# A change to a kernel

A Trainium2 kernel in Tile for eight cores. Each change is traced through the code before it is run; then its result is given, and at the end why.

## The inputs

From the reference program:

~~~python
kernel_name = 'mk_flamingo_gated_d1_seqx_r4_7540d6'
~~~

The reference program's inputs, by name, type and shape, before any split over the cores:

~~~text
x: bfloat16 [64, 128, 512]
ctx_512: bfloat16 [64, 128, 128]
g_xattn: bfloat16 [1]
g_ffn: bfloat16 [1]
L0_ffn_Wr: bfloat16 [512, 32]
L0_ffn_Wg: bfloat16 [32, 512, 352]
L0_ffn_Wu: bfloat16 [32, 512, 352]
L0_ffn_Wd: bfloat16 [32, 352, 512]
L0_ffn_Wsg: bfloat16 [512, 1408]
L0_ffn_Wsu: bfloat16 [512, 1408]
L0_ffn_Wsd: bfloat16 [1408, 512]
L0_ffn_Wse: bfloat16 [512, 1]
~~~

## The kernel

This version passes the check below. Parts that the changes do not touch are left out, as marked.

~~~python
import numpy as np
import concourse.bass as bass
import concourse.tile as tile
from concourse import mybir
BF = mybir.dt.bfloat16
F32 = mybir.dt.float32
ALU = mybir.AluOpType
ACTF = mybir.ActivationFunctionType
AX = mybir.AxisListType
ENG = mybir.EngineType
CORES = ("core_a", "core_b", "hbm")
NT = 8
EPS = 1e-5
BLOCKS = [[1, 2], [0, 3], [4, 5], [6], [7]]
# ... lines 15 to 20 stand in the diff
        "L0_ffn_Wu": (CORES, None, None),
        "L0_ffn_Wd": (CORES, None, None),
    }
def _consts():
# ... lines 25 to 34 left out
class Op:
    def __init__(self, n, eng, dur, fn, deps, prio, acq, rel, lat):
        self.n, self.eng, self.dur, self.fn, self.deps, self.prio = n, eng, dur, fn, deps, prio
        self.acq, self.rel, self.lat, self.end = acq, rel, lat, None
class Sched:
    def __init__(self, pools):
        self.pools = {k: [0.0] * n for k, n in pools.items()}
        self.ops, self.slot = [], {}
    def add(self, eng, dur, fn, deps=(), prio=0.0, acq=(), rel=(), lat=0.0):
        op = Op(len(self.ops), eng, dur, fn, [d for d in deps if d is not None], prio, list(acq), list(rel), lat)
        self.ops.append(op)
        return op
    def run(self):
        holds, ends = {}, {}
        for op in self.ops:
            for k in op.rel:
                holds[k] = holds.get(k, 0) + 1
        free, todo, order = {}, list(self.ops), []
        while todo:
            best = None
            per = {}
            for op in todo:
                if any(d.end is None for d in op.deps):
                    continue
                t = free.get(op.eng, 0.0)
                for d in op.deps:
# ... lines 61 to 63 left out
                for key, names in op.acq:
                    c = [(self.pools[p][i], p, i) for p in names for i in range(len(self.pools[p]))
                         if self.pools[p][i] is not None and (p, i) not in need.values()]
# ... lines 67 to 95 left out
def kernel(tc: tile.TileContext, ins: dict, outs: list) -> None:
# ... lines 97 to 100 left out
    GROUP = [list(range(8))]
    from contextlib import ExitStack
    with ExitStack() as es:
        P1 = es.enter_context(tc.tile_pool(name="p1", bufs=1))
        PS = es.enter_context(tc.tile_pool(name="ps", bufs=1, space=bass.MemoryType.PSUM))
        pid_s = nc.sync.partition_id()
        pid_v = nc.vector.partition_id()
        xs = P1.tile([128, NT, 512], BF, name="xs")
        cx = P1.tile([128, NT, 128], BF, name="cx")
# ... lines 110 to 114 left out
        nc.sync.dma_start(xs[:, 1:2], xr[:, 1:2])
        nc.sync.dma_start(cx[:, 2:8], cr[:, 2:8])
        nc.sync.dma_start(cx[:, 0:1], cr[:, 0:1])
        nc.sync.dma_start(xs[:, 2:3], xr[:, 2:3])
        cf = P1.tile([128, 452], F32, name="cf")
        nc.scalar.dma_start(cf[:], table[:, :])
        gx = P1.tile([128, 2], BF, name="gx")
        nc.scalar.dma_start(gx[:, 0:1], ins["g_xattn"][:].partition_broadcast(128))
        nc.scalar.dma_start(gx[:, 1:2], ins["g_ffn"][:].partition_broadcast(128))
        wr = P1.tile([128, 4, 33], BF, name="wr")
        nc.scalar.dma_start(wr[:, :, 0:32], ins["L0_ffn_Wr"][:, :].rearrange("(c p) e -> p c e", p=128))
        nc.scalar.dma_start(wr[:, :, 32:33], ins["L0_ffn_Wse"][:, :].rearrange("(c p) e -> p c e", p=128))
        wsg = P1.tile([128, 4, 1408], BF, name="wsg")
        wsu = P1.tile([128, 4, 1408], BF, name="wsu")
        wsd = P1.tile([128, 11, 512], BF, name="wsd")
# ... lines 130 to 134 left out
        nc.sync.dma_start(wsd[:], ins["L0_ffn_Wsd"][:, :].rearrange("(c p) h -> p c h", p=128))
        nc.sync.dma_start(xs[:, 3:4], xr[:, 3:4])
        weg = P1.tile([128, 4, 4, 352], BF, name="weg")
        weu = P1.tile([128, 4, 4, 352], BF, name="weu")
        wed = P1.tile([128, 4, 3, 512], BF, name="wed")
        for e in range(4):
            if e == 1:
                nc.sync.dma_start(xs[:, 4:5], xr[:, 4:5])
                nc.sync.dma_start(xs[:, 0:1], xr[:, 0:1])
            if e == 3:
                nc.sync.dma_start(xs[:, 5:8], xr[:, 5:8])
# ... lines 146 to 149 left out
        ident = P1.tile([128, 128], BF, name="ident")
        nc.vector.tensor_copy(ident[:], cf[:, 0:128])
        tri = P1.tile([128, 128], BF, name="tri")
        nc.gpsimd.tensor_copy(tri[:], cf[:, 128:256])
        ones = P1.tile([128, 128], BF, name="ones")
# ... lines 155 to 161 left out
        va = P1.tile([128, NT, 8, 17], BF, name="va")
        nc.gpsimd.memset(va[:, :, :, 16:17], 1.0)
        okk = P1.tile([128, NT, 8, 1], F32, name="okk")
        okm = P1.tile([128, 1], F32, name="okm")
        xz = P1.tile([128, 512], F32, name="xz")
        h0 = P1.tile([128, 578], BF, name="h0")
# ... lines 168 to 179 stand in the diff
        def builder(sd, weights, arrive, cc):
            st = {}
            def ps(key, shape, dt=F32):
                p, i = sd.slot[key]
                t = PS.tile(shape, dt, name="bank", tag=f"b{BANK[p] + i}")
                st[key] = t
                return t
            def sb(key, shape, dt=BF):
                p, i = sd.slot[key]
                t = P1.tile(shape, dt, name=p, tag=f"{p}_{i}")
                st[key] = t
                return t
            def keys(lo, hi, pool, tag, prio):
                js, n = slice(lo, hi), hi - lo
                c4 = cx[:, js].rearrange("t j (k d) -> t j k d", d=16)
                eng = nc.gpsimd if pool else nc.vector
                def f1():
                    st["sq", lo] = P1.tile([128, n, 8, 16], F32, name="sq", tag=tag)
                    eng.tensor_tensor(st["sq", lo][:], c4, c4, op=ALU.mult)
                def f2():
                    n2 = P1.tile([128, n, 8], F32, name=f"n2{lo}")
                    nc.vector.tensor_reduce(n2[:], st["sq", lo][:], axis=AX.X, op=ALU.add)
                    nc.vector.tensor_scalar(okk[:, js].rearrange("t j k o -> t j (k o)"), n2[:], 200.0, None, op0=ALU.is_le)
                o = sd.add("POOL" if pool else "DVE", 0.33 * n if pool else 0.2 * n, f1, [arrive["cx", lo]], prio)
# ... lines 204 to 216 stand in the diff
                    nc.gpsimd.tensor_tensor(rs, rs, nhalf, op=ALU.pow)
                def f3():
# ... lines 219 to 228 stand in the diff
                okd, vad = kdep
# ... lines 230 to 236 stand in the diff
                    ov["lo"], ov["hl"] = o3[:, 0], o3[:, 1].rearrange("p (c t) -> p c t", c=4)
                    ov["qt"] = o3[:, 2:4].rearrange("p n (c t) -> p n c t", c=4)
                def fkr():
                    kr = sb(K("kr"), [128, 8, 4, 16])
                    src = cx[:, j].rearrange("t (k d) -> t k d", d=16).unsqueeze(2).broadcast_to([128, 8, 4, 16])
                    if slow:
                        nc.gpsimd.tensor_copy(kr[:], src)
# ... lines 244 to 257 stand in the diff
                def ftk():
                    sb(K("kt"), [128, 2, 4, 128])
                    kp = ps(K("ktp"), [128, 4, 128], BF)
# ... lines 261 to 267 stand in the diff
                    if not z:
                        ov["qt"] = sb(K("qt"), [128, 1, 4, 128])[:]
                    qp = ps(K("qtp"), [128, nq, 4, 128], BF)
# ... lines 271 to 277 stand in the diff
                    def fsc(g=g):
                        sp = [ps(K("s", g, i), [128, 4, 128]) for i in range(4)]
                        for cc_ in range(2):
                            for par in range(2):
                                for n in range(nq):
                                    for i in range(4):
                                        r = slice(32 * i, 32 * i + 32)
                                        k_, q_ = st[K("kt")][r, par, 2 * g + cc_], ov["qt"][r, n, 2 * g + cc_]
                                        if slow:
# ... lines 287 to 293 stand in the diff
                        acq = [(K("e", g), ["e"])] if i == 0 else []
                        def first(g=g, i=i):
                            if i == 0:
                                sb(K("e", g), [128, 4, 4, 128])
                        eb = lambda i=i: ov["ef"][:, i % 2].rearrange("p (h t) -> p h t", h=4)
                        if slow:
                            def fex(g=g, i=i, first=first, eb=eb):
                                first()
# ... lines 302 to 306 left out
                                eh = P1.tile([128, 2, 4, 128], BF, name="eh", tag="a_0")
                                nc.vector.tensor_copy(eh[:, 0], eb())
                                nc.vector.tensor_tensor(eh[:, 1], eb(), eh[:, 0], op=ALU.subtract)
                                etp = PS.tile([128, 2, 4, 128], BF, name="etp", tag="b4")
                                for n in range(2):
                                    for h4 in range(4):
                                        nc.tensor.transpose(etp[:, n, h4], eh[:, n, h4], ident[:])
                                nc.scalar.copy(st[K("e", g)][:, i], etp[:, 0])
                                nc.scalar.copy(ov["elo"][:, g, i], etp[:, 1])
                            exs.append(sd.add("DVE", 4.0, fex, [osc] + exs[-1:], prio, acq=acq, rel=[K("s", g, i)]))
                        else:
                            def fex(g=g, i=i, first=first, eb=eb):
                                first()
                                nc.scalar.activation(st[K("e", g)][:, i], st[K("s", g, i)][:], ACTF.Exp)
                                if z:
                                    nc.scalar.activation(eb(), st[K("s", g, i)][:], ACTF.Exp)
# ... lines 323 to 329 stand in the diff
                                           lambda g=g, i=i, eb=eb, on=on: (nc.vector if on else nc.gpsimd).tensor_tensor(
                                               ov["elo"][:, g, i], eb(), st[K("e", g)][:, i], op=ALU.subtract), [o], prio)
                                prevz.append(o)
                            exs.append(o)
                    def fav(g=g):
                        av = ps(K("av", g), [128, 16, 17])
                        for i in range(4):
                            for cc_ in range(2):
                                for par in range(2):
                                    hd = 8 * cc_ + 2 * i + par
# ... lines 340 to 346 stand in the diff
                        nc.vector.reciprocal(rc[:], av[:, :, 16:17])
                        rc2 = P1.tile([128, 16, 1], F32, name="rc2")
# ... lines 349 to 366 stand in the diff
                    blk, pos = 0, 0
                hs = hT[blk][:, :, 128 * pos:128 * pos + 128]
                def fth():
# ... lines 370 to 376 stand in the diff
                    ol2 = sd.add("DVE", 0.6, lambda: nc.vector.tensor_tensor(ov["lo"], ov["nf"][:], hv(), op=ALU.subtract), [oh], prio)
                    def ftl():
                        hp = ps(K("hlp"), [128, 4, 128], BF)
                        for c in range(4):
                            nc.tensor.transpose(hp[:, c], ov["lo"][:, 128 * c:128 * c + 128], ident[:])
                    otl = sd.add("PE", 0.3, ftl, [ol2], prio, acq=[(K("hlp"), ["m"])])
                    ohl = sd.add("DVE", 0.33, lambda: nc.vector.tensor_copy(ov["hl"], st[K("hlp")][:]), [otl], prio, rel=[K("hlp")])
                def fzp():
                    zp = ps(K("zp"), [128, 33])
                    if z:
                        for n, hh in enumerate((hs, ov["hl"])):
                            for c in range(4):
                                nc.tensor.matmul(zp[:], hh[:, c], wr[:, c], start=n + c == 0, stop=n + c == 4)
# ... lines 390 to 396 stand in the diff
                ozs = sd.add("DVE", 0.13, lambda: nc.vector.tensor_scalar(sgg[:, j:j + 1], thp[:, j:j + 1], 1.0, tgq[:, 0:1], op0=ALU.add, op1=ALU.mult), [ozt], prio)
                orw = None
                if z:
                    def fr1():
                        lg = P1.tile([128, 32], F32, name="lg")
                        nc.vector.tensor_copy(lg[:], st[K("zp")][:, 0:32])
                        t8 = P1.tile([128, 8], F32, name="t8")
                        nc.vector.max(t8[:], lg[:])
                        nm = P1.tile([128, 1], F32, name="nm")
                        nc.vector.tensor_scalar(nm[:], t8[:, 0:1], -1.0, None, op0=ALU.mult)
                        st["rt"] = (lg, t8, nm)
                    def fr2():
                        lg, t8, nm = st["rt"]
                        pe = P1.tile([128, 32], F32, name="pe")
                        nc.scalar.activation(pe[:], lg[:], ACTF.Exp, bias=nm[:])
                        st["pe"] = pe
                    def fr3():
                        lg, t8, nm = st["rt"]
# ... lines 415 to 422 left out
                        if not slow:
                            nc.vector.tensor_reduce(okm[:], okk[:].rearrange("t j k o -> t (j k o)"), axis=AX.X, op=ALU.min)
                            nc.vector.tensor_scalar(h0[:, 576:577], okm[:], -1.0, 1.0, op0=ALU.mult, op1=ALU.add)
                            nc.vector.memset(h0[:, 577:578], 0.0)
# ... lines 427 to 433 stand in the diff
                    y = st[yk]
                    if j in DIRECT:
                        cc.remote_dma_broadcast_einops(ev[:, :, cs], y[:, cs], remote_sem=sem, repeat="R p f -> S p R f")
                        cc.wait_inc(sem, 16, acquire=[ev[:, :, cs]])
                    else:
                        cc.remote_dma_broadcast_einops(ev[:, :, :], y[:], remote_sem=sem, repeat="R p f -> S R p f")
                        cc.wait_inc(sem, 16, acquire=[ev[:, :, :]])
# ... lines 441 to 446 left out
                o = sd.add("POOL", 1.3, fbc, [dep], prio, lat=0.4)
                o = sd.add("DMA", 2.9 * part, nop, [o], prio, rel=[yk], lat=0.5)
                o = sd.add("SP", 0.1, fst, [o], prio, lat=1.5)
                sd.add("DMA", (2.9 if j in DIRECT else 6.2) * part, nop, [o], prio, lat=1.5)
            def ffn(b, js, deps, gates, sems, prio, hold=(0,), gpool=("g",)):
                n = 128 * len(js)
                B = lambda *a: a + (b, js[0])
                outs_a = []
                for f in range(11):
                    def fgu(f=f):
                        gu = ps(B("gu", f), [128, 2, 256])
# ... lines 458 to 486 stand in the diff
                held = {}
                for q, j in enumerate(js):
                    parts = 2 if j in SPLIT and j not in hold else 1
                    yk = ("y", j)
                    for k in range(parts):
                        cs = slice(512 // parts * k, 512 // parts * (k + 1))
                        def fdp(q=q, cs=cs, k=k, parts=parts):
# ... lines 494 to 500 stand in the diff
                                [o, gates[q]], prio, rel=[B("dp", q, k)])
                        else:
                            def fy(q=q, cs=cs, k=k, j=j, yk=yk):
                                if k == 0:
                                    sb(yk, [128, 512])
                                nc.vector.scalar_tensor_tensor(st[yk][:, cs], st[B("dp", q, k)][:], sgg[:, j:j + 1], xs[:, j, cs], op0=ALU.mult, op1=ALU.add)
                            o = sd.add("DVE", 0.62 / parts, fy, [o, gates[q], last], prio - 50, acq=[(yk, ["y"])] if k == 0 else [], rel=[B("dp", q, k)])
                            last = o
                            emit(j, yk, cs, sems.pop(0), o, prio - 50)
                    last = None
                return held
            def moe(sems, dep, held, prio, prev=None, j=0):
                def fg():
                    cc.remote_dma_broadcast_einops(g0[:], h0[:], remote_sem=sems[0], repeat="R p f -> S p R f")
                    cc.wait_inc(sems[0], 16, acquire=[g0[:]])
                og = sd.add("POOL", 1.3, fg, [dep], prio, lat=0.4)
                og = sd.add("DMA", 3.3, nop, [og], prio, lat=0.8)
                T = {}
                def tile_(name, shape, dt=BF, tag=None):
                    T[name] = P1.tile(shape, dt, name=name, tag=tag or name)
                    return T[name]
                def f1():
                    mo, wo, cu = tile_("mo", [128, 8, 4]), tile_("wo", [128, 8, 4]), tile_("cu", [128, 8, 4])
# ... lines 524 to 528 left out
                o1 = sd.add("DVE", 1.6, f1, [og], prio)
                def f2():
                    pp = ps(("pp",), [128, 8, 4])
                    nc.tensor.matmul(pp[:].rearrange("p i e -> p (i e)"), tri[:], T["mo"][:].rearrange("p i e -> p (i e)"), start=True, stop=False)
                    nc.tensor.matmul(pp[:].rearrange("p i e -> p (i e)"), ones[:], T["cu"][:].rearrange("p i e -> p (i e)"), start=False, stop=True)
                o2 = sd.add("PE", 0.1, f2, [o1], prio, acq=[(("pp",), ["m"])])
                def f3():
                    qs = tile_("qs", [128, 32, 1], F32)
                    qs3 = qs[:].rearrange("p (i e) o -> p i (e o)", e=4)
                    nc.vector.scalar_tensor_tensor(qs3, T["mo"][:], -2048.0, st[("pp",)][:], op0=ALU.mult, op1=ALU.add)
                    if prev is not None:
                        po = tile_("po", [128, 1, 4], F32)
                        nc.vector.tensor_copy(po[:, 0], prev[:, bass.ds(pid_v * 4, 4)])
                        nc.vector.tensor_tensor(qs3, qs3, po[:].broadcast_to([128, 8, 4]), op=ALU.add)
                    tile_("dm", [128, 32, 64], BF, "ov2")
                o3 = sd.add("DVE", 0.15, f3, [o2], prio, rel=[("pp",)])
                dms = []
                for k in range(4):
                    def f4(k=k):
                        nc.vector.tensor_tensor(T["dm"][:, 8 * k:8 * k + 8], T["qs"][:, 8 * k:8 * k + 8].broadcast_to([128, 8, 64]),
                                                cf[:, 384:448].unsqueeze(1).broadcast_to([128, 8, 64]), op=ALU.is_equal)
                    dms.append(sd.add("DVE", 0.6, f4, [o3], prio))
                dmv = lambda: T["dm"][:].rearrange("t (i e) p -> t i (e p)", e=4)
                def fcp():
                    cp = ps(("cp",), [128, 33])
# ... lines 554 to 580 left out
                def fws():
                    ws = tile_("ws", [128, 2], F32)
# ... lines 583 to 586 left out
                o = sd.add("PE", 0.6, fwp, dms, prio + 0.5, acq=[(("wp",), ["m"])])
                ows = sd.add("DVE", 0.5, fws, [o], prio + 0.5, rel=[("wp",)])
                dts = []
                for hf in range(2):
                    def fdt(hf=hf):
                        if hf == 0:
                            tile_("dt", [128, 2, 8, 128], BF, "ov1")
                        tp = ps(("tp", hf), [128, 8, 128], BF)
                        for i in range(8):
                            nc.tensor.transpose(tp[:, i], dmv()[:, i, 128 * hf:128 * hf + 128], ident[:])
                    o = sd.add("PE", 0.6, fdt, dms + dts[-1:], prio + 0.6, acq=[(("tp", hf), ["m"])])
                    dts.append(sd.add("ACT", 0.9, lambda hf=hf: nc.scalar.copy(T["dt"][:, hf], st[("tp", hf)][:]), [o], prio + 0.6, rel=[("tp", hf)]))
                eas = []
                for e in range(4):
                    def feg(e=e):
                        xe = T["xy"][:, 0:1024].rearrange("p (c s) -> p c s", c=4)
                        if e == 0:
                            tile_("ea", [128, 4, 3, 64], BF, "ov4")
                        gp = ps(("gp", e), [128, 2, 3, 64])
                        for k, w in enumerate((weg, weu)):
# ... lines 607 to 611 left out
                    def fet(e=e):
                        et = tile_(f"et{e % 2}", [128, 3, 64])
                        for m, fs in PARTS:
                            nc.scalar.activation(et[0:m, fs], st[("gp", e)][0:m, 0, fs], ACTF.Tanh, scale=0.5)
                    def fep(e=e):
                        ep, et, gp = tile_(f"ep{e % 2}", [128, 3, 64]), T[f"et{e % 2}"], st[("gp", e)]
                        for m, fs in PARTS:
                            nc.vector.scalar_tensor_tensor(ep[0:m, fs], et[0:m, fs], 1.0, gp[0:m, 0, fs], op0=ALU.add, op1=ALU.mult)
                            nc.vector.tensor_tensor(T["ea"][0:m, e, fs], ep[0:m, fs], gp[0:m, 1, fs], op=ALU.mult)
                    o = sd.add("PE", 1.0, feg, xes + [arrive["we"]], prio + 0.1 * e, acq=[(("gp", e), ["m"])])
                    o = sd.add("ACT", 0.3, fet, [o] + eas[-2:-1], prio + 0.1 * e)
                    eas.append(sd.add("DVE", 0.75, fep, [o], prio + 0.1 * e, rel=[("gp", e)]))
                yes = []
                for hf in range(2):
                    def fye(hf=hf):
                        yp = ps(("yp", hf), [128, 512])
                        for q in range(2):
                            for f in range(3):
                                m = 128 if f < 2 else 96
                                nc.tensor.matmul(yp[64 * q:64 * q + 64], T["ea"][0:m, 2 * hf + q, f], wed[0:m, 2 * hf + q, f], start=f == 0, stop=f == 2)
                    o = sd.add("PE", 1.6, fye, eas, prio, acq=[(("yp", hf), ["m"])])
                    yes.append(sd.add("DVE", 0.6, lambda hf=hf: nc.vector.tensor_scalar(
                        T["xy"][:, 1024 + 512 * hf:1536 + 512 * hf], st[("yp", hf)][:], T["ws"][:, hf:hf + 1], None, op0=ALU.mult), [o, ows], prio, rel=[("yp", hf)]))
# ... lines 635 to 666 stand in the diff
        def at(sd, t):
            o = sd.add("X%g" % t, t, lambda: None)
            return o
        def unfilled(dst):
            mn = P1.tile([128, 1], F32, name="mn")
            nc.vector.tensor_reduce(mn[:], cnt[:, 0:32], axis=AX.X, op=ALU.min)
            fl = P1.tile([128, 1], F32, name="fl")
# ... lines 674 to 680 stand in the diff
                arrive["x", j] = at(sd, t)
# ... lines 682 to 707 stand in the diff
        print("estimate", max(o.end for o in sd.ops))
        gi = P1.tile([128, 2], mybir.dt.int32, name="gi")
        unfilled(gi[:, 0:1])
        flag = nc.values_load(gi[0:1, 0:1], min_val=0, max_val=2048)
        with tc.If(flag > 0):
            for j in range(NT):
                if j == 0:
                    nc.vector.tensor_copy(gi[:, 1:2], cnt[:, 32:33])
                else:
                    unfilled(gi[:, 1:2])
                go = nc.values_load(gi[0:1, 1:2], min_val=0, max_val=2048)
                with tc.If(go > 0):
# ... lines 720 to 726 stand in the diff
                        keys, attn, ffn, moe = builder(sd, None, arrive, c2)
                        r = attn(j, 0.0, (None, None), slow=True)
                        hd = ffn(0, [j], [r[0]], [r[1]], [], 10.0, hold=(j,))
                        moe(c2.sems[0:3], r[2], hd[j], 5.0, prev=cnt, j=j)
                        for op in sd.run():
                            op.fn()
~~~

## The check

Each version is built for the chip and then run in the instruction-level simulator with its race detector on. The run must end, and the outputs must be finite and agree with the reference within bounds. A version can fail by a data race, a semaphore race, a deadlock, NaN or inf, wrong values, a read of memory that it has not written, or a refusal by the build. The simulator fills memory that was never written with NaN and refuses most reads of bytes that still belong to an earlier tile. Tile gives a tile its slot at its first write; tiles of one tag take their slots in the order in which the code first writes them, while other ready work may be reordered; a deadlock over slots is found when the kernel is built. The race detector takes semaphore waits and drains, with what follows from them, as order. Queue order serves between TensorE's matmuls and transposes, except in the row-tile case below; on another engine it does not order a compute instruction's write after an earlier compute instruction's read, whatever the distance. It also counts as data races, when nothing orders them, two engines on one PSUM bank and 32-partition quadrant, reads included; two matmuls from different row tiles of one tiling mode into one bank and quadrant; and two Pool instructions in which different Q7 cores both read or both write the same 16 partitions, the cores being counted from each operand's start partition. A wait on an engine's compute instruction covers its earlier compute instructions. Most reads of SBUF or PSUM bytes last written under another tensor's name are refused, padding included.

## Change 1, to the kernel above

~~~diff
--- before.py
+++ after.py
@@ -15,6 +15,12 @@
 DIRECT = (0, 5, 6, 7)
 SPLIT = (7,)
 HOP = 0.2
+ATT = [1, 2, 0, 3, 4, 5, 6, 7]
+TUNE = {
+    "att": [0.0, 10.0, 20.0, 30.0, 40.0, 50.0, 60.0, 70.0], "ffn": [35.0, 55.0, 75.0, 85.0, 90.0],
+    "kr": 0.0, "ln1": 0.0, "tr": 0.0, "sc": 0.0, "ex": 0.0, "av": 0.5, "nm": 0.0, "ln2": 0.0, "th": 0.0, "zp": 2.0,
+    "fa": -100.0, "dp": 0.2, "moe": -60.0, "op": 0.0,
+}
 def input_shard_spec():
     return {
         "L0_ffn_Wg": (CORES, None, None),
@@ -168,12 +174,13 @@
         hT = [P1.tile([128, 4, 128 * len(js)], BF, name=f"hT{b}") for b, js in enumerate(BLOCKS)]
         sgg = P1.tile([128, NT], F32, name="sgg")
         g0 = P1.tile([128, 8, 578], BF, name="g0")
-        rt = P1.tile([128, 8, 512], BF, name="rt")
+        rt = P1.tile([128, 512], BF, name="rt")
         cnt = P1.tile([128, 33], F32, name="cnt")
         every = [P1.tile([128, 8, 512], BF, name=f"every{j}") if j in DIRECT else
                  nc.dram_tensor(f"gath{j}", [8, 128, 512], BF) for j in range(NT)]
         thp = P1.tile([128, NT], F32, name="thp")
         nop = lambda: None
+        pt = P1.tile([128, 8, 512], BF, name="pt")
         pools = {"s": 4, "g": 2, "m": 2, "kr": 2, "xn": 2, "kt": 2, "qt": 2, "e": 2, "tm": 2, "h": 2, "t": 3, "u": 3,
                  "p": 2, "a": 2, "y": 3}
         BANK = {"s": 0, "g": 4, "m": 6}
@@ -204,13 +211,23 @@
                 o = sd.add("DVE", 0.15 + 0.17 * n, f2, [o], prio)
                 v = sd.add("POOL", 0.1 + 0.13 * n, lambda: nc.gpsimd.tensor_copy(va[:, js, :, 0:16], c4), [arrive["cx", lo]], prio + 2)
                 return o, v
-            def layernorm(tag, src, dsts, deps, prio, acq=(), dur=0.33, pool=False):
+            def layernorm(tag, src, dsts, deps, prio, acq=(), dur=0.33, pool=False, halves=None):
+                def f0():
+                    b8 = st["b8", tag] = P1.tile([128, 14], F32, name=f"b8{tag}")
+                    nc.vector.bn_stats(b8[:, 0:6], src[:, 0:256])
                 def f1():
-                    b8 = P1.tile([128, 8], F32, name=f"b8{tag}")
-                    mv, rs = b8[:, 6:8], b8[:, 0:1]
+                    if halves is None:
+                        b8 = P1.tile([128, 14], F32, name=f"b8{tag}")
+                    else:
+                        b8 = st["b8", tag]
+                    mv, rs = b8[:, 12:14], b8[:, 0:1]
                     st["ln", tag] = (mv, rs)
-                    nc.vector.bn_stats(b8[:, 0:6], src)
-                    nc.vector.bn_aggr(mv, b8[:, 0:6])
+                    if halves is None:
+                        nc.vector.bn_stats(b8[:, 0:6], src)
+                        nc.vector.bn_aggr(mv, b8[:, 0:6])
+                    else:
+                        nc.vector.bn_stats(b8[:, 6:12], src[:, 256:512])
+                        nc.vector.bn_aggr(mv, b8[:, 0:12].rearrange("p (n s) -> p n s", n=2))
                     nc.vector.tensor_scalar(rs, mv[:, 1:2], EPS, None, op0=ALU.add)
                 def f2():
                     mv, rs = st["ln", tag]
@@ -219,10 +236,14 @@
                     mv, rs = st["ln", tag]
                     for dst in dsts():
                         (nc.gpsimd if pool else nc.vector).tensor_scalar(dst, src, mv[:, 0:1], rs, op0=ALU.subtract, op1=ALU.mult)
-                o = sd.add("DVE", 0.95, f1, deps, prio)
+                if halves is None:
+                    o = sd.add("DVE", 0.95, f1, deps, prio)
+                else:
+                    o = sd.add("DVE", 0.34, f0, [halves[0]], prio)
+                    o = sd.add("DVE", 0.68, f1, [o, halves[1]], prio)
                 o = sd.add("POOL", 0.51, f2, [o], prio)
                 return sd.add("POOL" if pool else "DVE", 0.75 if pool else dur, f3, [o], prio, acq=acq)
-            def attn(j, prio, kdep, z=False, slow=False):
+            def attn(j, prio, kdep, z=False, slow=False, after=None):
                 z = z or slow
                 lead = j == 1 and not slow
                 nq = 2 if z else 1
@@ -230,7 +251,7 @@
                 K = lambda *a: a + (j,)
                 ov = {}
                 def zt():
-                    ov["elo"] = P1.tile([128, 2, 4, 4, 128], BF, name="elo_all", tag="ov0")
+                    ov["elo"] = pt[:].rearrange("p (g i) (h s) -> p g i h s", g=2, h=4)
                     ov["nf"] = P1.tile([128, 512], F32, name="nf", tag="ov1")
                     ov["ef"] = P1.tile([128, 2, 512], F32, name="ef", tag="ov2")
                     o3 = P1.tile([128, 4, 512], BF, name="o3", tag="ov3")
@@ -244,14 +265,14 @@
                     else:
                         (nc.vector if lead else nc.gpsimd).tensor_tensor(
                             kr[:], src, okk[:, j].unsqueeze(2).broadcast_to([128, 8, 4, 16]), op=ALU.mult)
-                okr = sd.add("DVE" if lead else "POOL", 0.57 if lead else 1.0, fkr, [okd, arrive.get("cx")], prio, acq=[(K("kr"), ["kr"])])
+                okr = sd.add("DVE" if lead else "POOL", 0.57 if lead else 1.0, fkr, [okd, arrive.get("cx"), after], prio + (0.5 if lead else TUNE["kr"]), acq=[(K("kr"), ["kr"])])
                 def dst1():
                     xn = sb(K("xn"), [128, 512])
                     if z:
                         zt()
                         return [xn[:], ov["nf"][:]]
                     return [xn[:]]
-                oxn = layernorm(f"1_{j}", xs[:, j], dst1, [arrive["x", j]] + ([okd] if z else []), prio, acq=[(K("xn"), ["xn"])], dur=0.8 if z else 0.33, pool=not z and not lead)
+                oxn = layernorm(f"1_{j}", xs[:, j], dst1, [arrive["x", j], after] + ([okd] if z else []), prio + (0 if lead else TUNE["ln1"]), acq=[(K("xn"), ["xn"])], dur=0.8 if z else 0.33)
                 olo = None
                 if z:
                     olo = sd.add("DVE", 0.6, lambda: nc.vector.tensor_tensor(ov["lo"], ov["nf"][:], st[K("xn")][:], op=ALU.subtract), [oxn], prio)
@@ -261,7 +282,7 @@
                     krv = st[K("kr")][:].rearrange("t k g d -> t (k g d)")
                     for c in range(4):
                         nc.tensor.transpose(kp[:, c], krv[:, 128 * c:128 * c + 128], ident[:])
-                otk = sd.add("PE", 0.3, ftk, [okr], prio, acq=[(K("ktp"), ["m"]), (K("kt"), ["kt"])], rel=[K("kr")])
+                otk = sd.add("PE", 0.3, ftk, [okr], prio + TUNE["tr"], acq=[(K("ktp"), ["m"]), (K("kt"), ["kt"])], rel=[K("kr")])
                 oe0 = sd.add("ACT", 0.57, lambda: nc.scalar.activation(st[K("kt")][:, 0], st[K("ktp")][:], ACTF.Copy, scale=cf[:, 448:449]), [otk], prio, rel=[K("ktp")])
                 oe1 = sd.add("DVE", 0.4, lambda: nc.vector.tensor_scalar(st[K("kt")][:, 1], st[K("ktp")][:], cf[:, 449:450], None, op0=ALU.mult), [otk], prio, rel=[K("ktp")])
                 def ftq():
@@ -271,7 +292,7 @@
                     for n, src in enumerate((st[K("xn")][:], ov["lo"]) if z else (st[K("xn")][:],)):
                         for c in range(4):
                             nc.tensor.transpose(qp[:, n, c], src[:, 128 * c:128 * c + 128], ident[:])
-                otq = sd.add("PE", 0.3 * nq, ftq, [oxn, olo], prio, acq=[(K("qtp"), ["m"]), (K("qt"), ["qt"])], rel=[K("xn")])
+                otq = sd.add("PE", 0.3 * nq, ftq, [oxn, olo], prio + TUNE["tr"], acq=[(K("qtp"), ["m"]), (K("qt"), ["qt"])], rel=[K("xn")])
                 oqe = sd.add("DVE", 0.33 * nq, lambda: nc.vector.tensor_copy(ov["qt"], st[K("qtp")][:]), [otq], prio, rel=[K("qtp")])
                 adds = []
                 for g in range(2):
@@ -287,7 +308,7 @@
                                             k_, q_ = q_, k_
                                         nc.tensor.matmul(sp[i][:, 2 * cc_ + par], k_, q_, start=n == 0, stop=n == nq - 1,
                                                          tile_position=(32 * i, 0))
-                    osc = sd.add("PE", 0.55 * nq, fsc, [oe0, oe1, oqe], prio, acq=[(K("s", g, i), ["s"]) for i in range(4)],
+                    osc = sd.add("PE", 0.55 * nq, fsc, [oe0, oe1, oqe], prio + TUNE["sc"], acq=[(K("s", g, i), ["s", "g", "m"] if lead and g else ["s"]) for i in range(4)],
                                  rel=[K("kt"), K("qt")])
                     exs = []
                     for i in range(4):
@@ -323,7 +344,7 @@
                             prev = [exs[-1]] if exs else []
                             if z and len(prevz) >= 2:
                                 prev.append(prevz[-2])
-                            o = sd.add("ACT", 0.48 * nq, fex, [osc] + prev, prio, acq=acq, rel=[K("s", g, i)])
+                            o = sd.add("ACT", 0.48 * nq, fex, [osc] + prev, prio + TUNE["ex"], acq=acq, rel=[K("s", g, i)])
                             if z:
                                 on = i % 2 == 0
                                 o = sd.add("DVE" if on else "POOL", 0.6 if on else 1.1,
@@ -340,7 +361,7 @@
                                     for n in range(nq):
                                         ex = (ov["elo"][:, g] if n else st[K("e", g)])[:, i, 2 * cc_ + par]
                                         nc.tensor.matmul(av[:, hd], ex, va[:, j, 4 * g + hd // 4], start=n == 0, stop=n == nq - 1)
-                    oav = sd.add("PE", 0.45 * nq, fav, exs + [vad], prio + (0.5 if g == 0 else 0), acq=[(K("av", g), ["m"])], rel=[K("e", g)])
+                    oav = sd.add("PE", 0.45 * nq, fav, exs + [vad], prio + (TUNE["av"] if g == 0 else 0), acq=[(K("av", g), ["m"])], rel=[K("e", g)])
                     def fnm(g=g):
                         av = st[K("av", g)]
                         rc = P1.tile([128, 16, 1], F32, name="rc")
@@ -349,18 +370,18 @@
                         nc.vector.tensor_scalar(rc2[:], rc[:], tg[:, 0:1], None, op0=ALU.mult)
                         tm = sb(K("tm", g), [128, 16, 16], F32)
                         nc.vector.tensor_tensor(tm[:], av[:, :, 0:16], rc2[:].broadcast_to([128, 16, 16]), op=ALU.mult)
-                    onm = sd.add("DVE", 0.85, fnm, [oav], prio, acq=[(K("tm", g), ["tm"])], rel=[K("av", g)])
+                    onm = sd.add("DVE", 0.85, fnm, [oav], prio + TUNE["nm"], acq=[(K("tm", g), ["tm"])], rel=[K("av", g)])
                     def fad(g=g):
                         xo = xz[:] if z else xs[:, j]
                         gs = slice(256 * g, 256 * g + 256)
                         (nc.vector if lead else nc.gpsimd).tensor_tensor(
                             xo[:, gs], st[K("tm", g)][:].rearrange("s h d -> s (h d)"), xs[:, j, gs], op=ALU.add)
-                    adds.append(sd.add("DVE" if lead else "POOL", 0.35 if lead else 0.63, fad, [onm], prio, rel=[K("tm", g)]))
+                    adds.append(sd.add("DVE" if lead else "POOL", 0.35 if lead else 0.63, fad, [onm], prio + TUNE["nm"], rel=[K("tm", g)]))
                 def dst2():
                     if z:
                         return [h0[:, 0:512], ov["nf"][:]]
                     return [sb(K("h"), [128, 512])[:]]
-                oh = layernorm(f"2_{j}", xz[:] if z else xs[:, j], dst2, adds, prio, acq=[(K("h"), ["h"])], dur=0.8 if z else 0.33, pool=not z and not lead)
+                oh = layernorm(f"2_{j}", xz[:] if z else xs[:, j], dst2, adds, prio + TUNE["ln2"], halves=adds, acq=[(K("h"), ["h"])], dur=0.8 if z else 0.33)
                 hv = lambda: h0[:, 0:512] if z else st[K("h")][:]
                 blk, pos = next((b, js.index(j)) for b, js in enumerate(BLOCKS) if j in js)
                 if slow:
@@ -370,7 +391,7 @@
                     hp = ps(K("htp"), [128, 4, 128], BF)
                     for c in range(4):
                         nc.tensor.transpose(hp[:, c], hv()[:, 128 * c:128 * c + 128], ident[:])
-                oth = sd.add("PE", 0.3, fth, [oh], prio, acq=[(K("htp"), ["m"])], rel=[K("h")])
+                oth = sd.add("PE", 0.3, fth, [oh], prio + TUNE["th"], acq=[(K("htp"), ["m"])], rel=[K("h")])
                 ohs = sd.add("ACT", 0.48, lambda: nc.scalar.copy(hs, st[K("htp")][:]), [oth], prio, rel=[K("htp")])
                 ohl = None
                 if z:
@@ -390,7 +411,7 @@
                     else:
                         for c in range(4):
                             nc.tensor.matmul(zp[:, 32:33], hs[:, c], wr[:, c, 32:33], start=c == 0, stop=c == 3)
-                ozp = sd.add("PE", 0.15 * nq, fzp, [ohs, ohl, arrive["wr"]], prio + 2, acq=[(K("zp"), ["m"])])
+                ozp = sd.add("PE", 0.15 * nq, fzp, [ohs, ohl, arrive["wr"]], prio + TUNE["zp"], acq=[(K("zp"), ["m"])])
                 def fth2():
                     nc.scalar.activation(thp[:, j:j + 1], st[K("zp")][:, 32:33], ACTF.Tanh, scale=0.5)
                 ozt = sd.add("ACT", 0.1, fth2, [ozp], prio, rel=[K("zp")])
@@ -427,7 +448,7 @@
                     o = sd.add("DVE", 0.4, fr1, [ozp], prio, rel=[K("zp")])
                     o = sd.add("ACT", 0.15, fr2, [o], prio)
                     orw = sd.add("DVE", 1.0, fr3, [o], prio)
-                return ohs, ozs, orw
+                return ohs, ozs, orw, osc
             def emit(j, yk, cs, sem, dep, prio):
                 ev = every[j]
                 def fbc():
@@ -458,29 +479,29 @@
                         for k, w in enumerate((wsg, wsu)):
                             for c in range(4):
                                 nc.tensor.matmul(gu[:, k, 0:n], w[:, c, 128 * f:128 * f + 128], hT[b][:, c, 0:n], start=c == 0, stop=c == 3)
-                    o = sd.add("PE", 8 * (0.005 + n / 1950), fgu, deps + [arrive["w1" if f < 3 else "w2"]], prio + f * 0.01,
+                    o = sd.add("PE", 8 * n / 1950, fgu, deps + [arrive["w1" if f < 3 else "w2"]], prio + f * 0.01,
                                acq=[(B("gu", f), gpool)])
                     def fta(f=f):
                         t = sb(B("t", f), [128, 256])
                         nc.scalar.activation(t[:, 0:n], st[B("gu", f)][:, 0, 0:n], ACTF.Tanh, scale=0.5)
-                    ot = sd.add("ACT", 0.05 + n * 0.00084, fta, [o], -100 + prio * 0.01, acq=[(B("t", f), ["t"])])
+                    ot = sd.add("ACT", 0.05 + n * 0.00084, fta, [o], TUNE["fa"] + prio * 0.01, acq=[(B("t", f), ["t"])])
                     def fp(f=f):
                         p = sb(B("p", f), [128, 256])
                         nc.vector.scalar_tensor_tensor(p[:, 0:n], st[B("t", f)][:, 0:n], 1.0, st[B("gu", f)][:, 0, 0:n], op0=ALU.add, op1=ALU.mult)
-                    op = sd.add("DVE", 0.07 + n * 0.00105, fp, [ot], -100 + prio * 0.01, acq=[(B("p", f), ["p"])], rel=[B("gu", f), B("t", f)])
+                    op = sd.add("DVE", 0.07 + n * 0.00105, fp, [ot], TUNE["fa"] + prio * 0.01, acq=[(B("p", f), ["p"])], rel=[B("gu", f), B("t", f)])
                     copy = True
                     ou = None
                     if copy:
                         def fu(f=f):
                             u = sb(B("u", f), [128, 256])
                             nc.scalar.copy(u[:, 0:n], st[B("gu", f)][:, 1, 0:n])
-                        ou = sd.add("ACT", 0.05 + n * 0.00084, fu, [o, ot], -100 + prio * 0.01, acq=[(B("u", f), ["u"])], rel=[B("gu", f)])
+                        ou = sd.add("ACT", 0.05 + n * 0.00084, fu, [o, ot], TUNE["fa"] + prio * 0.01, acq=[(B("u", f), ["u"])], rel=[B("gu", f)])
                     def fa(f=f, copy=copy):
                         if f == 0:
                             sb(B("a"), [128, 11, 256])
                         src = st[B("u", f)][:, 0:n] if copy else st[B("gu", f)][:, 1, 0:n]
                         nc.vector.tensor_tensor(st[B("a")][:, f, 0:n], st[B("p", f)][:, 0:n], src, op=ALU.mult)
-                    oa = sd.add("DVE", 0.14 if copy else 0.07 + n * 0.00105, fa, [op, ou] + outs_a[:1], -100 + prio * 0.01,
+                    oa = sd.add("DVE", 0.07 + n * 0.00052 if copy else 0.07 + n * 0.00105, fa, [op, ou] + outs_a[:1], TUNE["fa"] + prio * 0.01,
                                 acq=[(B("a"), ["a"])] if f == 0 else [], rel=[B("p", f), B("u", f) if copy else B("gu", f)])
                     outs_a.append(oa)
                 last = None
@@ -494,7 +515,7 @@
                             dp = ps(B("dp", q, k), [128, 512 // parts])
                             for f in range(11):
                                 nc.tensor.matmul(dp[:], st[B("a")][:, f, 128 * q:128 * q + 128], wsd[:, f, cs], start=f == 0, stop=f == 10)
-                        o = sd.add("PE", 2.95 / parts, fdp, outs_a + [arrive["wsd"]], prio + 0.2, acq=[(B("dp", q, k), ["m"])], rel=[B("a")])
+                        o = sd.add("PE", 2.89 / parts, fdp, outs_a + [arrive["wsd"]], prio + TUNE["dp"], acq=[(B("dp", q, k), ["m"])], rel=[B("a")])
                         if j in hold:
                             held[j] = sd.add("DVE", 0.62, lambda q=q, cs=cs, k=k, j=j: nc.vector.scalar_tensor_tensor(
                                 xz[:, cs], st[B("dp", q, k)][:], sgg[:, j:j + 1], xz[:, cs], op0=ALU.mult, op1=ALU.add),
@@ -635,32 +656,25 @@
                 pts = []
                 for i in range(8):
                     def fop(i=i):
-                        if i == 0:
-                            tile_("pt", [128, 8, 512], BF, "ov0")
                         op_ = ps(("op", i), [128, 512])
                         for hf in range(2):
                             nc.tensor.matmul(op_[:], T["dt"][:, hf, i], T["xy"][:, 1024 + 512 * hf:1536 + 512 * hf], start=hf == 0, stop=hf == 1)
-                    o = sd.add("PE", 0.54, fop, yes + dts + ([first] if i else []), prio + 0.01 * i, acq=[(("op", i), ["m"])])
+                    o = sd.add("PE", 0.54, fop, yes + dts + ([first] if i else []), prio + TUNE["op"] + 0.01 * i, acq=[(("op", i), ["m"])])
                     if i == 0:
                         first = o
                     act = True
                     pts.append(sd.add("ACT" if act else "DVE", 0.48 if act else 0.6, lambda i=i, act=act: (
-                        nc.scalar.copy if act else nc.vector.tensor_copy)(T["pt"][:, i], st[("op", i)][:]), [o], prio + 0.01 * i, rel=[("op", i)]))
+                        nc.scalar.copy if act else nc.vector.tensor_copy)(pt[:, i], st[("op", i)][:]), [o], prio + 0.01 * i, rel=[("op", i)]))
                 def fa2a():
-                    cc.remote_dma_broadcast_einops(rt[:], T["pt"][:], remote_sem=sems[1], rearrange="R p S f -> S p R f")
-                    cc.wait_inc(sems[1], 16, acquire=[rt[:]])
+                    o = cc.remote_dma_broadcast_einops(rt[:], pt[:], remote_sem=sems[1], reduce="R p S f -> S p f", op=ALU.add)
+                    cc.wait_inc(sems[1], o, acquire=[rt[:]], acquire_for_writing=[pt[:]])
                 oa = sd.add("POOL", 1.3, fa2a, pts, prio, lat=0.4)
                 oa = sd.add("DMA", 2.9, nop, [oa], prio, lat=0.8)
-                def fsm():
-                    sp_ = ps(("sum",), [128, 512])
-                    for i in range(8):
-                        nc.tensor.matmul(sp_[:], ident[:], rt[:, i], start=i == 0, stop=i == 7)
-                osm = sd.add("PE", 2.15, fsm, [oa, held], prio, acq=[(("sum",), ["m"])])
                 yk = ("y", j)
                 def ffin():
                     y = sb(yk, [128, 512])
-                    nc.vector.tensor_tensor(y[:], st[("sum",)][:], xz[:], op=ALU.add)
-                o = sd.add("DVE", 0.62, ffin, [osm, held], prio, acq=[(yk, ["y"])], rel=[("sum",)])
+                    nc.vector.tensor_tensor(y[:], rt[:], xz[:], op=ALU.add)
+                o = sd.add("DVE", 0.62, ffin, [oa, held], prio, acq=[(yk, ["y"])])
                 emit(j, yk, slice(0, 512), sems[2], o, prio)
             prevz = []
             return keys, attn, ffn, moe
@@ -674,7 +688,7 @@
             nc.vector.tensor_scalar(fl[:], mn[:], 64.0, None, op0=ALU.is_lt)
             nc.vector.tensor_tensor(dst, fl[:], cnt[:, 32:33], op=ALU.add)
         shared = [g0[:], rt[:]]
-        with tc.collective(replica_groups=GROUP, shared_outs=[*shared, *(d[:, :, :] for d in every)], sems=11) as cc:
+        with tc.collective(replica_groups=GROUP, shared_outs=[*shared, *(d[:, :, :] for d in every)], shared_ins=[pt[:]], sems=11) as cc:
             sd = Sched(pools)
             arrive = {("cx", 1): at(sd, 3.2), ("cx", 2): at(sd, 5.5), ("cx", 0): at(sd, 5.8), "wr": at(sd, 5.6), "w1": at(sd, 9.0), "w2": at(sd, 15.0), "wsd": at(sd, 19.5), "we": at(sd, 36.0)}
             for j, t in ((1, 3.8), (2, 6.2), (3, 20.0), (4, 23.5), (0, 24.0), (5, 33.0), (6, 33.0), (7, 33.0)):
@@ -682,26 +696,25 @@
             osems = list(cc.sems[0:8])
             keys, attn, ffn, moe = builder(sd, None, arrive, cc)
             k1 = keys(1, 2, False, "ov1", 0)
-            k2 = keys(2, 8, True, "ov0", 3)
+            k2 = keys(2, 8, True, "ov2", 3)
             k0 = keys(0, 1, True, "ov1", 5)
             for o in k0:
                 o.deps.append(k1[0])
             res = {}
-            for n, j in enumerate((1, 2, 0, 3, 4, 5, 6, 7)):
+            for n, j in enumerate(ATT):
                 kd = k1 if j == 1 else k0 if j == 0 else k2
                 if j == 0:
                     kd = (sd.add("DVE", 0.0, lambda: None, [k0[0], k2[0]]), k0[1])
-                res[j] = attn(j, 10.0 * n, kd, z=j == 0)
-            FP = [35.0, 55.0, 75.0, 85.0, 90.0]
+                res[j] = attn(j, TUNE["att"][n], kd, z=j == 0, after=res[ATT[n - 2]][3] if n > 1 else None)
             dma0 = sd.add("DMA", 36.0, nop, [], -1000)
             held = None
             for b, js in enumerate(BLOCKS):
                 n = sum(0 if j == 0 else 2 if j in SPLIT else 1 for j in js)
                 mine, osems = osems[:n], osems[n:]
-                hd = ffn(b, js, [res[j][0] for j in js], [res[j][1] for j in js], mine, FP[b],
+                hd = ffn(b, js, [res[j][0] for j in js], [res[j][1] for j in js], mine, TUNE["ffn"][b],
                          gpool=("g", "m", "s") if b >= 3 else ("g", "m"))
                 held = hd.get(0, held)
-            moe(cc.sems[8:11], res[0][2], held, -60)
+            moe(cc.sems[8:11], res[0][2], held, TUNE["moe"])
             with tc.manual_schedule(engines={ENG.PE, ENG.Activation, ENG.DVE, ENG.Pool, ENG.SP}):
                 for op in sd.run():
                     op.fn()
@@ -720,7 +733,7 @@
                     if j == 0:
                         nc.vector.memset(cnt[:, 0:32], 0.0)
                     nc.sync.dma_start(xs[:, j], xr[:, j])
-                    with tc.collective(replica_groups=GROUP, shared_outs=[*shared, every[j][:, :, :]], sems=3) as c2:
+                    with tc.collective(replica_groups=GROUP, shared_outs=[*shared, every[j][:, :, :]], shared_ins=[pt[:]], sems=3) as c2:
                         sd = Sched(pools)
                         zero = at(sd, 0.0)
                         arrive = dict.fromkeys(["cx", "wr", "w1", "w2", "wsd", "we", ("x", j)], zero)
~~~

### Trace

1. The hunks in order.
   - `ATT` and `TUNE` are added as host constants.
   - `rt` shrinks from [128,8,512] to [128,512]. `pt` [128,8,512] becomes a standing tile.
   - `layernorm` gains `f0`, `halves` and a 14-wide `b8`.
   - `attn` gains `after`. `elo` becomes a view of `pt`. Priorities are read from `TUNE`, and both layer norms lose `pool`.
   - The lead's second score group may take `s`, `g` or `m` banks.
   - `attn` returns `osc` as a fourth item.
   - `ffn` durations change, and its priorities are read from `TUNE`.
   - In `moe`, tag `ov0` is dropped, a reducing remote DMA goes into `rt`, and the `("sum",)` bank and its eight matmuls are removed.
   - Both collectives gain `shared_ins=[pt[:]]`.
   - `k2` scratch moves from `ov0` to `ov2`.

2. Constants. `TUNE["att"]` is 0, 10, ..., 70, equal to the old `10.0 * n`. `TUNE["ffn"]` equals the old `FP`. `av` 0.5, `zp` 2.0, `fa` -100, `dp` 0.2 and `moe` -60 equal the replaced literals. The lead's `kr` priority gains 0.5. Every key used (`att`, `ffn`, `kr`, `ln1`, `tr`, `sc`, `ex`, `av`, `nm`, `ln2`, `th`, `zp`, `fa`, `dp`, `moe`, `op`) is in the dictionary.

3. Space. `rt` goes from 8192 to 1024 bytes per partition. `pt` adds 8192, while both printed 8192-byte users of `ov0` leave. Each `b8` grows by 24 bytes, padding aside, over about sixteen names. Even if an unseen line still keeps `ov0`, growth is about 1 KiB plus the small `b8` growth. The total cannot be formed from the printed lines.

4. Does `k2` fit and order in `ov2`? `sq` is 6*8*16*4 = 3072 bytes, and `ef` is 2*512*4 = 4096. For j=0, `kd` depends on `k2[0]`, the op whose `f2` reads `sq`. `oxn` takes `okd` when `z`, so `zt()` and the first `ef` write are emitted after the reduce of `sq`. `dm` (32*64*2 = 4096) comes only in `moe`, after `h0` is broadcast, hence after the exponentials. Tag order is sq, ef, dm. In `ov1`, `k0` and `k1` are still followed by `nf` and then `dt`. No reversed slot use appears.

5. The `elo` view. `pt[:].rearrange("p (g i) (h s) -> p g i h s", g=2, h=4)` gives 2*4*4*128 = 4096 elements, which is 8*512. `[:, g, i]` is [128,4,128], matching `eb()`, and `(ov["elo"][:, g])[:, i, 2*cc_+par]` is [128,128]. For g=0,i=0 it is row 0 of `pt`, for g=1,i=1 row 5, for g=1,i=3 row 7. Each is written by DVE, Pool or (slow) ACT before `fav` reads it. The later `pt[:, i]` copies from `op` banks overwrite the same tile under the same name, so the access history orders them after the PE reads. All eight rows are written before `fa2a`, since it depends on `pts`.

6. Split statistics. `f0` depends on `adds[0]`, which writes columns 0:256, and writes `b8[:, 0:6]`. `f1` depends on `f0` and `adds[1]`, writes 6:12, and aggregates 12 values viewed as [128,2,6] into 12:14. Is the variance still that of 512 elements? Each half covers 256 elements, so equal-count groups are merged. `rs` overwrites column 0 only after the aggregate reads it, and dependency tracking supplies that wait. `mv` at 12:14 is untouched by `rs`. With `halves=None`, the first norm keeps one statistic over 512 and writes 0:6 before reading 0:6; columns 6:12 are never read. For j=0 the source is `xz`, whose halves come from the two `fad` calls. This closes on both paths.

7. `after`. For n=2, `ATT[0]` is 1, so attention for block 0 waits on block 1's last score; for n=7 it waits on `ATT[5]`, block 5. Every dependency points backwards, so there is no cycle. At most two blocks hold `kr` and `xn` before their scores, matching two slots each. The fallback's `attn` call omits `after`; `None` is filtered out in `add`.

8. Lead scores in other banks. With g=1, four keys each choose a distinct slot, since taken pairs are excluded by `need.values()`. `BANK` places `s` at 0..3, `g` at 4..5, `m` at 6..7. A score tile of 4*128*4 bytes is 2 KiB, one bank. Do two row tiles share a bank? The four `i` have four different banks, so row tiles stay apart. The PSUM page of the Trainium skill makes a bank and quadrant the collision unit. Later users of banks 4..7 get the same tag and wait for its release, and `rel=[K("s", g, i)]` returns the right slot. This part closes.

9. Norms moved to DVE. `pool` defaults to False, so `f3` runs on `nc.vector` with bf16 or fp32 SBUF operands and [P,1] scalars of one dtype. `rs` comes from Pool as before, with a tracked cross-engine wait.

10. Return value. `res[j][0..2]` and `r[0..2]` keep their positions, and `[3]` is `osc`, bound by the loop's last trip g=1.

11. The reduction. `"R p S f -> S p f"`: sender r's slice for destination s is `pt[:, s]`, and destination s receives the sum over r, [128,512], which is `rt`'s shape. Before, `rt[:, r]` for r = 0..7 were summed on PE, so the sum is the same. Does it start from unwritten `rt`? The string names no prior contents of `rt`; the call's body is not printed. The DMA page of the Trainium skill lists an inline elementwise ADD unit for reductions, and ties per-element accumulate to the GpSimd path. The DMA op is scheduled on `POOL`. The wait uses the count `o` returned by the call instead of fixed 16, on `sems[1]`, used by nothing else in that collective.

12. Could peers read `pt` while it is rewritten? `pt` is in `shared_ins`, and `acquire_for_writing=[pt[:]]` regains it at the wait. After `fa2a` the fast path does not write `pt`; the fallback writes it only in the next collective, past that wait. `rt` is acquired before `ffin` reads it, and the Pool wait precedes the DVE read by a tracked dependency.

13. Values. The sum is rounded to bf16 in `rt`, perhaps more than once, where PSUM summed in fp32. The contributions were already bf16, and `y` is bf16 too, so extra error is a few parts in a thousand of the routed term. The bound is not printed.

14. Removed block. `osm` waited on `oa` and `held`, and `ffin` now takes both directly. `xz` is thus final before the add. Nothing printed still reads `("sum",)` or `T["pt"]`.

15. Weighing. No certain fault appears. The riskiest new access is the reducing read of every core's `pt` into `rt`, closed by `shared_ins` and the wait with `acquire=[rt[:]], acquire_for_writing=[pt[:]]`. What remains is a builder objection to a bf16 reduction, or rounding. The forecast is a pass.

Verdict before the run: it passes the check (chance of passing: 73 in 100).

### Result

The version failed with a data race.

~~~text
concourse.bass_interp.WorkerRaceCondition: Worker process crashed during simulation: 1 (exit code 1), 2 (exit code 1), 3 (exit code 1), 4 (exit code 1), 5 (exit code 1), 6 (exit code 1), 7 (exit code 1), 8 (exit code 1)
Worker 1 raised bass_rust.RaceCondition: Multi-core race on pt_181: prior op issued by core 0, current op issued by core 5 (detected on core 0)
READ(pt_181) without proper synchronization with prior op WRITE(pt_181) which is core 0 Activation instruction #147, but this READ is only synchronized with core 0 Activation instructions through #90.
Prior Instruction I-1917 : ACT TensorCopy wait:S[PE_88]>=964 out=[dt.bfloat16@pt_181_set+2560:[[4096, 128], [1, 512]]] in=[dt.float32@bank_1901_set:[[512, 128], [1, 512]]]  update:S[Activation_88]++1 layer=timed_kernel
Current Instruction I-1942 :  PL RemoteDMABroadcastHostgenTriggerAnt wait:S[Activation_88]>=146 out=[dt.bfloat16@rt_174_set:[[512, 128], [1, 512]]] in=[dt.bfloat16@pt_181_set:[[4096, 128], [1, 4096]]] contiguous_bytes=1024 remote_sem=110 remote_sem_name=collective_9_88 local_sem_update=SyncUpdate(sync_type='semaphore', id=112, ant_name='DMAHOSTGEN0_88', update_mode='sem-add-imm', update_value=16, update_reg=None) src_stride_d=1024 src_stride_i=262144 src_stride_j=0 dst_stride_s=0 dst_stride_i=262144 dst_stride_j=0 dim_i=128 dim_j=1 dst_shared=False cce=1 cce_dtype=6 replica_group_size=8 port_p [cut]
Prior Instruction Traceback:
File "kernel.py", line 720, in kernel
op.fn()
File "kernel.py", line 666, in <lambda>
pts.append(sd.add("ACT" if act else "DVE", 0.48 if act else 0.6, lambda i=i, act=act: (
Current Instruction Traceback:
File "kernel.py", line 720, in kernel
op.fn()
~~~

## Trying a fix

The message: core 5's `RemoteDMABroadcastHostgenTriggerAnt` reads core 0's `pt_181` knowing core 0's Activation only through #90. Core 0's Activation #147 writes offset 2560 = 5*512, row `pt[:, 5]`, core 5's slice. The local wait `S[Activation_88]>=146` covers core 5's own copies only; the instruction line is cut after `port_p`. Step 12 guarded only rewriting. `reduce=` turned the push into a pull from eight peers' sources, while `pt` is filled inside the collective, so nothing tells a receiver that the peers' `pts` copies ended. A repair must carry that news: each core pushes a token made from all eight rows of its `pt`, and the pull waits for all tokens, 8*2 = 16, on a semaphore of its own. Tokens land in `rt`, which the pull overwrites afterwards. The fallback runs the same `fa2a`, so its collective needs the fourth semaphore too.

~~~diff
--- before.py
+++ after.py
@@ -667,4 +667,8 @@
                         nc.scalar.copy if act else nc.vector.tensor_copy)(pt[:, i], st[("op", i)][:]), [o], prio + 0.01 * i, rel=[("op", i)]))
                 def fa2a():
+                    tk = tile_("tk", [128, 64])
+                    nc.gpsimd.tensor_copy(tk[:].rearrange("p (i f) -> p i f", i=8), pt[:, :, 0:8])
+                    cc.remote_dma_broadcast_einops(rt[:].rearrange("p (i f) -> p i f", i=8), tk[:], remote_sem=sems[3], repeat="R p f -> S p R f")
+                    cc.wait_inc(sems[3], 16, acquire=[rt[:]], block_collective=True)
                     o = cc.remote_dma_broadcast_einops(rt[:], pt[:], remote_sem=sems[1], reduce="R p S f -> S p f", op=ALU.add)
                     cc.wait_inc(sems[1], o, acquire=[rt[:]], acquire_for_writing=[pt[:]])
@@ -689,5 +693,5 @@
             nc.vector.tensor_tensor(dst, fl[:], cnt[:, 32:33], op=ALU.add)
         shared = [g0[:], rt[:]]
-        with tc.collective(replica_groups=GROUP, shared_outs=[*shared, *(d[:, :, :] for d in every)], shared_ins=[pt[:]], sems=11) as cc:
+        with tc.collective(replica_groups=GROUP, shared_outs=[*shared, *(d[:, :, :] for d in every)], shared_ins=[pt[:]], sems=12) as cc:
             sd = Sched(pools)
             arrive = {("cx", 1): at(sd, 3.2), ("cx", 2): at(sd, 5.5), ("cx", 0): at(sd, 5.8), "wr": at(sd, 5.6), "w1": at(sd, 9.0), "w2": at(sd, 15.0), "wsd": at(sd, 19.5), "we": at(sd, 36.0)}
@@ -715,5 +719,5 @@
                          gpool=("g", "m", "s") if b >= 3 else ("g", "m"))
                 held = hd.get(0, held)
-            moe(cc.sems[8:11], res[0][2], held, TUNE["moe"])
+            moe(cc.sems[8:12], res[0][2], held, TUNE["moe"])
             with tc.manual_schedule(engines={ENG.PE, ENG.Activation, ENG.DVE, ENG.Pool, ENG.SP}):
                 for op in sd.run():
@@ -734,5 +738,5 @@
                         nc.vector.memset(cnt[:, 0:32], 0.0)
                     nc.sync.dma_start(xs[:, j], xr[:, j])
-                    with tc.collective(replica_groups=GROUP, shared_outs=[*shared, every[j][:, :, :]], shared_ins=[pt[:]], sems=3) as c2:
+                    with tc.collective(replica_groups=GROUP, shared_outs=[*shared, every[j][:, :, :]], shared_ins=[pt[:]], sems=4) as c2:
                         sd = Sched(pools)
                         zero = at(sd, 0.0)
@@ -741,5 +745,5 @@
                         r = attn(j, 0.0, (None, None), slow=True)
                         hd = ffn(0, [j], [r[0]], [r[1]], [], 10.0, hold=(j,))
-                        moe(c2.sems[0:3], r[2], hd[j], 5.0, prev=cnt, j=j)
+                        moe(c2.sems[0:4], r[2], hd[j], 5.0, prev=cnt, j=j)
                         for op in sd.run():
                             op.fn()
~~~

The Pool copy reads bytes of every `pt` row, so it waits for all eight Activation copies; the token follows it, and the Pool wait for 16 precedes the pull. Each core sends before it waits, so no cycle forms. `tk` costs 128 bytes per partition and one more semaphore per collective. The risks are the rearranged view of `rt` as destination, the short 128-byte runs, and a fault behind the first one. A pass is more likely than not. Chance of passing: 70 in 100.

The patched version passed the check.

The run confirms that the token order is enough in the checker; the patched version was not run on a chip. It cures the fault and keeps the reducing pull. It gives up overlap: Pool is held until every core's token has arrived, and the collective's later sends with it. No run tried `acquire=[rt[:]]` without `block_collective=True`, so the Pool wait is not proven necessary. The fallback takes the same order through the shared `fa2a`; the output shown does not say whether that path ran.

## Why change 1 failed

The deciding rule is that a `reduce=` broadcast reads the peers' sources, so each peer's writes of its source must be ordered before this core's trigger. It is a rule of the collective call. Before the change the `rearrange=` push needed no such edge: each sender read its own `pt` after its own copies, and the 16 awaited before `rt` was read counted arriving data.

On a chip a receiver running ahead of core 0 would sum old `elo` bytes from `pt`, so the message shows real harm there (not run), beyond the checker's objection.

The trace in hindsight. Step 11 went wrong. It noted "sender r's slice for destination s" but assumed the data was sent, as in the push, and never asked what makes a peer's `pt` complete before this core pulls it. Step 12 asked only the reverse hazard, "Could peers read `pt` while it is rewritten?", and step 15 closed the access with `shared_ins` and the wait. That wait guards only this core's uses after the transfer, and the message shows that `shared_ins` did not order the peers' writes before it. Step 12 also spoke of a "Pool wait" before the DVE read, but without `block_collective=True` the `wait_inc` runs nothing on Pool: the read of `rt` in `ffin` itself waits for the count.

The printed lines showed the gap: `fa2a` depends on `pts`, the local core's copies, and the `wait_inc` follows the call. Step 11's count `o` is the count of peers' reads (64), not of arriving data, so it could not have served as readiness; the patched version uses a semaphore of its own for that. Step 15 named only a builder objection or rounding; neither is what the first run reported, and the patched version passed with the bf16 reduction in place.

To carry over. For every cross-core pull (`reduce=`), and so when a push (`rearrange=`) becomes one, look for an order from every peer's write of its source to this core's trigger; local dependencies and a later `wait_inc` give none.
